# A change to a kernel

A Trainium2 kernel in raw Bass. Each change is traced through the code before it is run; then its result is given, and at the end why.

## The kernel

This version passes the check below. Parts that the changes do not touch are left out, as marked.

~~~python
from contextlib import ExitStack
import concourse.bass as bass
import numpy as np
from concourse import mybir
F32 = mybir.dt.float32
F32R = mybir.dt.float32r
I32 = mybir.dt.int32
ALU = mybir.AluOpType
ACT = mybir.ActivationFunctionType
B, C, T = 64, 32, 512
D, HQ, HK = 128, 32, 8
REP = HQ // HK
PAGES, PSIZE, NPP = 64, 32, 16
L = NPP * PSIZE
RANK, LORAS = 16, 32
CONDS = 16
P = 128
BT = P // C
# ... lines 19 to 25 stand in the diff
NU = B * HK
# ... lines 27 to 34 stand in the diff
TWO_PI = 2.0 * np.pi
C1 = 6.28125
C2 = float(np.float32(1.93500518798828125e-3))
# ... lines 38 to 40 left out
def ge(eng, sem, val):
    if not isinstance(val, int) or val > 0:
        eng.wait_ge(sem, val)
def build(nc, x, cond_row, id_row, bt_row, idx_pages, seq_tok, seq_all, w0, w3, wb, bias,
# ... lines 45 to 47 left out
    with ctx:
        def sb(name, shape, dt=F32):
            return ctx.enter_context(nc.sbuf_tensor(name, shape, dt))
        def rounded(name, region_at, offset, n):
            return nc.alloc_sbuf_tensor_at(name, [P, n], F32R, offset=region_at + 4 * offset)
# ... lines 53 to 70 stand in the diff
            at[0] += n
            assert at[0] <= 2 * KV
# ... lines 73 to 79 left out
        a4 = [inK(BT * HC * RANK).rearrange("p (c n) -> p c n", c=HC) for _ in range(4)]
        b4 = [inK(T) for _ in range(4)]
        hT = [inK(P) for _ in range(4)]
        w0_sb = inK(CONDS * C).rearrange("p (k d) -> p k d", k=CONDS)
        la_sb = inK(LORAS * HC * RANK).rearrange("p (k n) -> p k n", k=LORAS)
        CSZ = 27 * T
        atC = -(-nc.sbuf_base // 32) * 32
        regC = sb("regC", [P, CSZ])
        at[0] = 0
        def inC(n):
            at[0] += n
            assert at[0] <= CSZ
            return regC[:, at[0] - n:at[0]]
        def parts(name, n):
            at[0] += n
            assert at[0] <= CSZ
            return rounded(name, atC, at[0] - n, n)[:, :]
# ... lines 97 to 104 left out
        st_sb = [inC(T) for _ in range(2)]
        sq_sb = inC(T)
        qn_sb = qr_sb[0].rearrange("p (k d) -> p k d", k=4)[:, 0:2, :]
        hmask = qr_sb[0][0:BT * RANK, 2 * P:3 * P]
# ... lines 109 to 120 stand in the diff
        ident = sb("ident", [P, P])
        iota = sb("iota", [P, L])
        rowc = sb("rowc", [P, 1])
        seqt = sb("seqt", [P, NT], I32)
        pos = sb("pos", [P, NT])
# ... lines 126 to 138 stand in the diff
        epsc = sb("epsc", [P, 1])
        nmx = sb("nmx", [P, 4])
        rs = sb("rs", [P, 4])
        rinv = sb("rinv", [P, 4])
        hold = sb("hold", [P, 4])
        S = [ctx.enter_context(nc.psum_tensor(f"S{i}", [P, 1024], F32)) for i in range(2)]
        bank4 = [ctx.enter_context(nc.psum_tensor(f"bank{i}", [P, 512], F32)) for i in range(4, 8)]
        bank = [S[0][:, 0:512], S[0][:, 512:1024], S[1][:, 0:512], S[1][:, 512:1024]] + [b[:, :] for b in bank4]
        pTA, pTB, oP, yP = bank[4:8]
        S0 = 512 - 9 * PSIZE
        scores = [S[i][:, S0:S0 + KW] for i in range(2)]
# ... lines 150 to 156 stand in the diff
        s_hmm, s_hT, s_mm1, s_x2 = sem("s_hmm"), sem("s_hT"), sem("s_mm1"), sem("s_x2")
# ... lines 158 to 164 stand in the diff
        s_vp, s_vc = sem("s_vp"), sem("s_vc")
        s_vst = [sem(f"s_vst{i}") for i in range(2)]
# ... lines 167 to 181 stand in the diff
        block = ctx.enter_context(nc.Block())
        @block.sync
        def _(sp):
            SP = [mybir.EngineType.SP]
            for dst, src in ((seqt[:], seq_tok), (invf, invf_c), (rowc[:], row_c), (qn_sb[:, 0, :], qn), (qn_sb[:, 1, :], kn)):
                sp.dma_start(dst, src).then_inc(s_rope_in, 16)
# ... lines 188 to 195 left out
            def load_tile(i, j):
                sp.dma_start(x_sb[j], x[bass.ds(i * 4 + j, 1)].rearrange("a p n -> p (a n)")).then_inc(s_xin[j], 16)
                _, rows = nc.values_load_multi_w_load_instructions(
# ... lines 199 to 210 left out
                    sp.wait_ge(s_mm1, i * 4 - 3 + j)
                    load_tile(i, j)
# ... lines 213 to 219 stand in the diff
            def load_pages(b, par):
                _, pages = nc.values_load_multi_w_load_instructions(
                    btab[0:1, bass.ds(b * NPP, NPP)], engines=SP, min_val=0, max_val=PAGES - 1)
                for n in range(NPP):
                    sp.dma_start(k_sb[par][:, n, :, :].rearrange("p h t -> p (h t)"),
                                 kT_cache[bass.ds(pages[n], 1)].rearrange("a p n -> p (a n)")).then_inc(s_k[par], 16)
            def load_own(b, par):
                sp.dma_start(k_sb[par][:, NPP, :, :].rearrange("p h t -> p (h t)"),
                             qkT_d[bass.ds(b, 1), :, HK:QKB, :].rearrange("a p e n -> p (a e n)")).then_inc(s_k[par], 16)
# ... lines 229 to 235 stand in the diff
            load_pages(0, 0)
            def store_qk(e, t):
                sp.wait_ge(s_qT, e * NT + t + 1)
                sp.dma_start(qkT_d[t * BT:(t + 1) * BT, :, bass.ds(e, 1), :].rearrange("b p a n -> p b (a n)"),
                             st_sb[t % 2].rearrange("p (b n) -> p b n", b=BT)).then_inc(s_qst[t % 2], 16)
            with sp.Fori(0, (QKB - 2) // 2) as ee:
                for k in range(2):
                    e = ee * 2 + k
                    for t in range(NT):
                        store_qk(e, t)
                        if t == NT - LAG:
                            sp.dma_start(w_raw[k],
                                         wqk[bass.ds(e + 2, 1)].rearrange("a p c n -> p (a c n)")).then_inc(s_w, 16)
            with sp.Fori(QKB - 2, QKB) as e:
                for t in range(NT):
                    store_qk(e, t)
            for j in range(2):
# ... lines 253 to 286 stand in the diff
            PL = [mybir.EngineType.Pool]
            pool.wait_ge(s_small, SMALL)
            pool.wait_ge(s_wts, 2 * WTS)
            def pick(i, j):
                ge(pool, s_hmm, i * 4 - 3 + j)
                _, rows = nc.values_load_multi_w_load_instructions(
                    ids[0:1, bass.ds(i * 16 + 4 * j, BT)], engines=PL, min_val=0, max_val=LORAS - 1)
                for b in range(BT):
                    nc.gpsimd.tensor_copy(a4[j][:, :, b * RANK:(b + 1) * RANK],
                                          la_sb[:, bass.ds(rows[b], 1), :].rearrange("p a (c r) -> p (a c) r", c=HC))\
                        .then_inc(s_pick[j], 1)
            for j in range(4):
                pick(0, j)
            with pool.Fori(1, NT // 4) as i:
                for j in range(4):
                    pick(i, j)
# ... lines 303 to 322 stand in the diff
                qv = qr_sb[t % 4].rearrange("p (h d) -> p h d", h=4)
                for lo, hi in ((0, HD), (HD, 0)):
                    nc.gpsimd.tensor_tensor(qv[:, :, lo:lo + HD], t1_sb[t % 2][:, :, lo:lo + HD],
                                            t2_sb[t % 2][:, :, hi:hi + HD], ALU.add).then_inc(s_qr, 1)
            for t in range(NT):
                add_halves(0, t)
            with pool.Fori(1, QKB) as e:
# ... lines 330 to 351 stand in the diff
                _, cs = nc.values_load_multi_w_load_instructions(
                    cond[0:1, bass.ds(tile * BT, BT)], engines=[mybir.EngineType.Activation], min_val=0, max_val=CONDS - 1)
                for b in range(BT):
                    at = slice(b * C, (b + 1) * C)
                    nc.scalar.copy(dst[at, at], table[at, bass.ds(cs[b], 1), :].rearrange("p a d -> p (a d)")).then_inc(done, 1)
            def tile1a(i, last):
                for j in range(4):
                    act.wait_ge(s_tx1, i * 4 + j + 1)
                    nc.scalar.copy(x1T_sb[j], bank[4 + j]).then_inc(s_x1T, 1)
                    if not last:
                        pick(bd0[j], w0_sb, i * 4 + (4 + j), s_pick0[j])
                for j in range(4):
                    act.wait_ge(s_tx2, i * 4 + j + 1)
                    nc.scalar.copy(x2T_hi[:, :, bass.ds((i * 4 + j) * P, P)],
                                   bank[4 + j].rearrange("p (c n) -> p c n", c=HC)).then_inc(s_x2T, 1)
# ... lines 367 to 373 stand in the diff
                if c == 0:
                    act.wait_ge(s_w, 16 * block + 16)
                at = slice(c * T, (c + 1) * T)
                nc.scalar.copy(w_hi[k][:, at], w_raw[k][:, at]).then_inc(s_whi, 1)
# ... lines 378 to 430 left out
            def split_k(n, u, pair):
                b, h = u // HK % 2, u % HK
# ... lines 433 to 462 stand in the diff
                exps(u, u)
# ... lines 464 to 469 stand in the diff
                for u in range(ROT):
# ... lines 471 to 477 stand in the diff
            def link(ins):
                chain[0] += 1
                ins.then_inc(s_dve, 1)
                dve.wait_ge(s_dve, chain[0])
            def tile1a(i):
                for j in range(4):
                    dve.wait_ge(s_mm0, i * 4 + j + 1)
                    nc.vector.tensor_tensor(x1_sb[j], bank[j], x_sb[j], ALU.add).then_inc(s_x1, 1)
# ... lines 486 to 494 left out
            def x2_low(i):
                for j in range(4):
                    at = bass.ds((i * 4 + j) * P, P)
                    dve.wait_ge(s_x2T, i * 4 + j + 1)
                    nc.vector.tensor_tensor(x2T_lo[:, :, at], bank[4 + j].rearrange("p (c n) -> p c n", c=HC),
                                            x2T_hi[:, :, at].bitcast(F32), ALU.subtract).then_inc(s_x2lo, 1)
            def split_w(block, k, c):
                dve.wait_ge(s_whi, block * HC + (c + 1))
                at = slice(c * T, (c + 1) * T)
                nc.vector.tensor_tensor(w_lo[k][:, at], w_raw[k][:, at], w_hi[k][:, at].bitcast(F32), ALU.subtract)\
                    .then_inc(s_wlo, 1)
# ... lines 506 to 512 stand in the diff
            for k in range(2):
                for c in range(HC):
# ... lines 515 to 534 left out
            for c in range(HC):
                split_w(VB, 0, c)
# ... lines 537 to 543 stand in the diff
                for half, sign in ((0, 1.0), (HD, -1.0)):
                    w = qn_sb[:, k, half:half + HD].unsqueeze(1).to_broadcast([P, NT, HD])
                    nc.vector.tensor_tensor(tabs[:, 2 * k, :, half:half + HD], cos3, w, ALU.mult)
                    last = nc.vector.scalar_tensor_tensor(out=tabs[:, 2 * k + 1, :, half:half + HD], in0=sin3, scalar=sign,
# ... lines 548 to 550 left out
            def rotate(e, t, k):
# ... lines 552 to 556 left out
                for m, dst in ((0, t1_sb), (1, t2_sb)):
                    for h in range(4):
                        last = nc.vector.scalar_tensor_tensor(
# ... lines 560 to 574 left out
            def make_mask(b, par):
                nc.vector.tensor_scalar(mask[par][:, 0:L], iota[:], seqf[:, bass.ds(b, 1)], NEG, ALU.is_ge, ALU.mult)\
                    .then_inc(s_mask, 1)
            def split_k(n, u):
# ... lines 579 to 587 stand in the diff
                    dve.wait_ge(s_mask, b + 1)
# ... lines 589 to 636 stand in the diff
                for u in range(ROT):
                    step(g + 1, u, g)
# ... lines 639 to 645 stand in the diff
                for c in range(4):
                    last = nc.tensor.transpose(dst[:, c * P:(c + 1) * P], src[:, c * P:(c + 1) * P], ident[:])
                return last
            def tile1a(i):
# ... lines 650 to 658 left out
                for j in range(4):
                    pe.wait_ge(s_x1T, i * 4 + j + 1)
                    pe.wait_ge(s_pick[j], i * 4 + 4)
                    for c in range(HC):
                        last = nc.tensor.matmul(bank[4 + j][0:BT * RANK, 0:P], a4[j][:, c, :],
# ... lines 664 to 710 left out
            pe.wait_ge(s_vc, VB * NT)
# ... lines 712 to 715 left out
                block_qk(ee * 2 + 1, 1, False)
                block_qk(ee * 2 + 2, 0, False)
# ... lines 718 to 723 stand in the diff
                    for at in halves:
# ... lines 725 to 778 stand in the diff
                for u in range(ROT, UG):
                    step(g, u, None)
                for u in range(ROT):
# ... lines 782 to 790 stand in the diff
    import concourse.bacc as bacc
# ... lines 792 to 798 left out
    arrays = {
# ... lines 800 to 806 left out
        "w0": np.tile(np.asarray(L0_cond_weights).transpose(1, 0, 2), (BT, 1, 1)),
        "w3": np.tile(np.asarray(L3_cond_weights).transpose(1, 0, 2), (BT, 1, 1)),
        "wb": np.asarray(L1_cond_base_weight).reshape(T, HC, P).transpose(2, 1, 0),
        "bias": np.asarray(L1_cond_base_bias).reshape(1, T),
        "lora_a": lora_a,
# ... lines 812 to 818 stand in the diff
        "v_cache": np.asarray(L2_cond_v_cache).reshape(PAGES * PSIZE, HK * D),
        "ident_c": np.eye(P, dtype=np.float32),
        "iota_c": np.tile(np.arange(L, dtype=np.float32), (P, 1)),
        "row_c": (np.arange(P) % C).astype(np.float32).reshape(P, 1),
        "invf_c": np.tile((1.0 / 10000.0 ** (np.arange(0, D, 2) / D)).astype(np.float32), (P, 1)),
# ... lines 824 to 832 left out
~~~

## The check

Each version is built for the chip and then run in the instruction-level simulator with its race detector on. The run must end, and the outputs must be finite and agree with the reference within bounds. A version can fail by a data race, a semaphore race, a deadlock, NaN or inf, wrong values, a read of memory that it has not written, or a refusal by the build. The simulator fills memory that was never written with NaN and refuses most reads of bytes that still belong to an earlier tile.

## Change 1, to the kernel above

~~~diff
--- before.py
+++ after.py
@@ -19,7 +19,6 @@
 NT = B // BT
 HC = T // P
 KW = (NPP + 1) * PSIZE
-PW = 5 * P
 QKB = HQ // 4 + HK // 4
 VB = HK // 4
 UG = BT * HK
@@ -27,8 +26,10 @@
 SPLIT_AT = 5
 SPLIT_LAG = 4
 LAG = 3
-ROT = 9
-WO_HEADS = [0, 5, 5, 5, 5, 5, 5, 2]
+ROT = 24
+H2 = HQ // 2
+WO_AT = {UG - 2: 0, UG - 1: 2, 0: 4, 1: 6, 2: 8, 3: 11, 4: 14, 5: H2}
+WO_SPLIT = 8
 SCALE = 1.0 / float(np.sqrt(D))
 EPS = 1e-6
 NEG = -1e30
@@ -53,18 +54,27 @@
         def sem(name):
             return ctx.enter_context(nc.semaphore(name))
         qkT_d = nc.dram_tensor("qkT_d", (B, D, QKB, P), F32, kind="Internal").ap()
-        v_d = nc.dram_tensor("v_d", (NT * P, HK * D), F32, kind="Internal").ap()
+        v_d = nc.dram_tensor("v_d", (REP, NT * P, VB, D), F32, kind="Internal").ap()
+        oT_d = nc.dram_tensor("oT_d", (NT, D, BT, T), F32, kind="Internal").ap()
         x2_d = nc.dram_tensor("x2_d", (NT, P, T), F32, kind="Internal").ap()
         atA = -(-nc.sbuf_base // 32) * 32
         regA = sb("regA", [P, HQ * T])
         x2T_hi, x2T_lo = (rounded(f"x2T_{part}", atA, i * HC * NT * P, HC * NT * P)[:, :].rearrange("p (c n) -> p c n", c=HC)
                           for i, part in enumerate(("hi", "lo")))
-        wo_sb = regA[:, :].rearrange("p (h n) -> p h n", h=HQ)
-        KSZ, VSZ = (NPP + 1) * HK * PSIZE, 5 * HK * D
-        KV = KSZ + VSZ
+        WSZ = H2 * T
+        wo_hi, wo_lo = (rounded(f"wo_{part}", atA, i * WSZ, WSZ)[:, :] for i, part in enumerate(("hi", "lo")))
+        wo_raw = regA[:, WSZ:2 * WSZ]
+        KSZ, VSZ, OSZ = (NPP + 1) * HK * PSIZE, 4 * HK * D, VB * D
+        KV = KSZ + VSZ + OSZ
+        atK = -(-nc.sbuf_base // 32) * 32
         regK = sb("regK", [P, 2 * KV])
         k_sb = [regK[:, i * KV:i * KV + KSZ].rearrange("p (s h t) -> p s h t", s=NPP + 1, h=HK) for i in range(2)]
-        v_sb = [regK[:, i * KV + KSZ:(i + 1) * KV].rearrange("p (k n) -> p k n", k=5) for i in range(2)]
+        v_sb = [regK[:, i * KV + KSZ:i * KV + KSZ + VSZ].rearrange("p (k n) -> p k n", k=4) for i in range(2)]
+        vo_sb = [regK[:, i * KV + KSZ + VSZ:(i + 1) * KV] for i in range(2)]
+        wo3_raw = regK[:, 0:WSZ]
+        wo3_lo = rounded("wo3_lo", atK, 0, WSZ)[:, :]
+        o3_raw = [regK[:, KV + i * H2 * P:KV + (i + 1) * H2 * P] for i in range(2)]
+        o3_parts = [rounded(f"o3_{part}", atK, KV + (2 + i) * H2 * P, H2 * P)[:, :] for i, part in enumerate(("hi", "lo"))]
         tabs = regK[:, KV:KV + 4 * NT * D].rearrange("p (k t d) -> p k t d", k=4, t=NT)
         at = [0]
         def inK(n):
@@ -109,12 +119,16 @@
         invf, seqi = qr_sb[0][:, 3 * P:3 * P + D // 2], qr_sb[0][:, 3 * P + D // 2:4 * P].bitcast(I32)
         idxi = qr_sb[1][:, 0:B * 4].bitcast(I32)
         at[0] = 0
-        oT = inC(HQ * P).rearrange("p (h n) -> p h n", h=HQ)
-        p_sb = [inC(PW) for _ in range(4)]
-        pT_sb = [inC(PW) for _ in range(2)]
+        oT_hi, oT_lo = (parts(f"oT_{part}", H2 * P) for part in ("hi", "lo"))
+        o3_hi, o3_lo = ((x, y) for x, y in zip((oT_hi, oT_lo), o3_parts))
+        p_sb = [inC(KW) for _ in range(4)]
+        po_sb = [inC(P) for _ in range(2)]
+        pT_sb = [inC(L) for _ in range(2)]
+        pTo_sb = inC(P)
+        o_st = inC(T)
         x2r = inC(T)
-        x3_sb = inC(T)
         q_sb = [inC(HK * P) for _ in range(2)]
+        xy = [o_st, x2r]
         k_hi, k_lo, q_hi, q_lo = ([parts(f"{name}{i}", n) for i in range(2)]
                                   for name, n in (("k_hi", KW), ("k_lo", KW), ("q_hi", P), ("q_lo", P)))
         mask = [sb(f"mask{i}", [P, KW]) for i in range(2)]
@@ -126,13 +140,13 @@
         seqf = sb("seqf", [P, B])
         HD = D // 2
         ang, turns, red = (regK[:, KV + (i + 4) * NT * HD:KV + (i + 5) * NT * HD] for i in range(3))
-        idx_all = sb("idx_all", [P, B * 4], I32)
+        idx_all = sb("idx_all", [P, (B + 1) * 4], I32)
         idx = [sb(f"idx{i}", [P, 4], I32) for i in range(4)]
         cond = sb("cond", [1, B], I32)
         ids = sb("ids", [1, B], I32)
         btab = sb("btab", [1, B * NPP], I32)
         w3_sb = sb("w3_sb", [P, CONDS, C])
-        bd3 = sb("bd3", [P, P])
+        bd3 = [pT_sb[i][:, 0:P] for i in range(2)]
         ss = sb("ss", [P, 4, 4])
         sd = sb("sd", [P, 4, 4])
         rstd = sb("rstd", [P, 4, 4])
@@ -150,7 +164,7 @@
         s_small, s_rope_in = sem("s_small"), sem("s_rope_in")
         s_wts = sem("s_wts")
         s_xin = [sem(f"s_xin{j}") for j in range(4)]
-        s_ones, s_zero = sem("s_ones"), sem("s_zero")
+        s_ones, s_zero, s_zero3 = sem("s_ones"), sem("s_zero"), sem("s_zero3")
         s_pick = [sem(f"s_pick{j}") for j in range(4)]
         s_pick0 = [sem(f"s_pick0{j}") for j in range(4)]
         s_mm0, s_x1, s_tx1, s_x1T = sem("s_mm0"), sem("s_x1"), sem("s_tx1"), sem("s_x1T")
@@ -158,7 +172,7 @@
         s_tx2, s_x2T = sem("s_tx2"), sem("s_x2T")
         s_x2st = [sem(f"s_x2st{j}") for j in range(4)]
         s_ang, s_sin, s_tab, s_dve = sem("s_ang"), sem("s_sin"), sem("s_tab"), sem("s_dve")
-        s_vz, s_pad, s_idx0 = sem("s_vz"), sem("s_pad"), sem("s_idx0")
+        s_idx0 = sem("s_idx0")
         s_w, s_whi, s_wlo = sem("s_w"), sem("s_whi"), sem("s_wlo")
         s_x2lo = sem("s_x2lo")
         s_khi, s_klo = sem("s_khi"), sem("s_klo")
@@ -167,15 +181,22 @@
         s_pj, s_ss, s_sd, s_rstd = sem("s_pj"), sem("s_ss"), sem("s_sd"), sem("s_rstd")
         s_rot, s_qr, s_tq, s_qT = sem("s_rot"), sem("s_qr"), sem("s_tq"), sem("s_qT")
         s_qst = [sem(f"s_qst{i}") for i in range(2)]
-        s_wo_in, s_idx = sem("s_wo_in"), sem("s_idx")
+        s_wo_in, s_wohi, s_wolo = sem("s_wo_in"), sem("s_wohi"), sem("s_wolo")
+        s_idx = sem("s_idx")
         s_k = [sem(f"s_k{i}") for i in range(2)]
         s_v = [sem(f"s_v{i}") for i in range(2)]
         s_vs = [sem(f"s_vs{i}") for i in range(2)]
-        s_mask, s_qk, s_mx, s_exp = sem("s_mask"), sem("s_qk"), sem("s_mx"), sem("s_exp")
-        s_ri, s_p, s_ta, s_tb = sem("s_ri"), sem("s_p"), sem("s_ta"), sem("s_tb")
-        s_evA, s_evB, s_pv, s_oev = sem("s_evA"), sem("s_evB"), sem("s_pv"), sem("s_oev")
-        s_wo, s_x3, s_bd3, s_l3 = sem("s_wo"), sem("s_x3"), sem("s_bd3"), sem("s_l3")
-        s_out, s_outst, s_x2r = sem("s_out"), sem("s_outst"), sem("s_x2r")
+        s_qhi, s_qp = sem("s_qhi"), sem("s_qp")
+        s_mask, s_qk, s_mx, s_exp, s_ri, s_p = (sem(f"s_{x}") for x in ("mask", "qk", "mx", "exp", "ri", "p"))
+        s_ta, s_tb, s_evA, s_evB = sem("s_ta"), sem("s_tb"), sem("s_evA"), sem("s_evB")
+        s_pv, s_po = sem("s_pv"), sem("s_po")
+        s_ohi, s_oev, s_ost, s_ostst = sem("s_ohi"), sem("s_oev"), sem("s_ost"), sem("s_ostst")
+        s_wo, s_x2r, s_x2y, s_x2yst = sem("s_wo"), sem("s_x2r"), sem("s_x2y"), sem("s_x2yst")
+        s_o3 = [sem(f"s_o3{i}") for i in range(2)]
+        s_xy = [sem(f"s_xy{i}") for i in range(2)]
+        s_o3hi, s_o3lo, s_wo3, s_x3 = sem("s_o3hi"), sem("s_o3lo"), sem("s_wo3"), sem("s_x3")
+        s_bd3 = [sem(f"s_bd3{i}") for i in range(2)]
+        s_l3, s_out, s_outst = sem("s_l3"), sem("s_out"), sem("s_outst")
         SMALL = 16 * 8
         WTS = 16 * 4
         KLOAD = 16 * (NPP + 2)
@@ -213,7 +234,8 @@
             for j in range(VB):
                 for t in range(NT):
                     sp.wait_ge(s_vc, j * NT + t + 1)
-                    sp.dma_start(v_d[t * P:(t + 1) * P, j * T:(j + 1) * T], st_sb[t % 2]).then_inc(s_vst[t % 2], 16)
+                    sp.dma_start(v_d[:, t * P:(t + 1) * P, j, :].rearrange("r p d -> p r d"),
+                                 st_sb[t % 2].rearrange("p (r d) -> p r d", r=REP)).then_inc(s_vst[t % 2], 16)
                 sp.wait_ge(s_vp, (j + 1) * NT)
                 sp.wait_ge(s_w, 16 * (2 + j))
                 sp.dma_start(w_raw[j], wqk[j].rearrange("p c n -> p (c n)")).then_inc(s_w, 16)
@@ -229,7 +251,9 @@
                 sp.dma_start(q_sb[par][:, :],
                              qkT_d[bass.ds(b, 1), :, 0:HK, :].rearrange("a p e n -> p (a e n)")).then_inc(s_k[par], 16)
             def load_own_v(b, par):
-                sp.dma_start(v_sb[par][0:C, 4, :], v_d[bass.ds(b * C, C), :]).then_inc(s_vs[par], 16)
+                for r in range(REP):
+                    sp.dma_start(vo_sb[par][r * C:(r + 1) * C, :],
+                                 v_d[r, bass.ds(b * C, C), :, :].rearrange("p j d -> p (j d)")).then_inc(s_vs[par], 16)
             sp.wait_ge(s_x2T, NT)
             for j in range(4):
                 sp.wait_ge(s_x2st[j], 16 * (NT // 4))
@@ -253,34 +277,63 @@
                 sp.wait_ge(s_qst[j], 16 * QKB * NT // 2)
                 sp.wait_ge(s_vst[j], 16 * VB * NT // 2)
             load_own(0, 0)
-            sp.wait_ge(s_vz, 1)
             load_own_v(0, 0)
             load_pages(1, 1)
             load_own(1, 1)
-            sp.wait_ge(s_vz, 2)
             load_own_v(1, 1)
-            for h in range(4):
-                sp.dma_start(wo_sb[:, h * 8:(h + 1) * 8, :], wo[:, h * 8:(h + 1) * 8, :]).then_inc(s_wo_in, 16)
+            sp.dma_start(wo_raw, wo[0]).then_inc(s_wo_in, 16)
             def group(g, first, last):
-                for k in range(2 if last else 4):
-                    b = g * 4 + (k + 2)
-                    par = k % 2
-                    sp.wait_ge(s_klo, g * UG + HK * (k + 1))
-                    load_pages(b, par)
-                    load_own(b, par)
-                    sp.wait_ge(s_pv, g * UG + HK * (k + 1))
-                    load_own_v(b, par)
-                    if k == 1 and not first:
-                        sp.wait_ge(s_out, g)
-                        sp.dma_start(out[bass.ds(g - 1, 1)].rearrange("a p n -> p (a n)"), x3_sb).then_inc(s_outst, 16)
-                ge(sp, s_outst, g * 16)
-                sp.dma_start(x2r, x2_d[bass.ds(g, 1)].rearrange("a p n -> p (a n)")).then_inc(s_x2r, 16)
+                for k in range(BT):
+                    b = g * BT + (k + 2)
+                    if not (last and k >= 2):
+                        sp.wait_ge(s_klo, g * UG + HK * (k + 1))
+                        load_pages(b, k % 2)
+                        sp.wait_ge(s_qp, g * UG + HK * (k + 1))
+                        load_own(b, k % 2)
+                        sp.wait_ge(s_po, g * (2 * BT) + 2 * (k + 1))
+                        load_own_v(b, k % 2)
+                    sp.wait_ge(s_ost, g * BT + (k + 1))
+                    sp.dma_start(oT_d[bass.ds(g, 1), :, k, :].rearrange("a p n -> p (a n)"), o_st).then_inc(s_ostst, 16)
+                    if last and k == 2:
+                        sp.wait_ge(s_klo, NU - HK)
+                        sp.wait_ge(s_po, NU // 4 - 2)
+                        sp.dma_start(wo3_raw, wo[1]).then_inc(s_wo_in, 16)
+                    if k == 0 and not first:
+                        sp.wait_ge(s_x2y, g)
+                        sp.dma_start(x2_d[bass.ds(g - 1, 1)].rearrange("a p n -> p (a n)"), x2r).then_inc(s_x2yst, 16)
+                    if k == 1:
+                        ge(sp, s_x2yst, g * 16)
+                        sp.dma_start(x2r, x2_d[bass.ds(g, 1)].rearrange("a p n -> p (a n)")).then_inc(s_x2r, 16)
             group(0, True, False)
             with sp.Fori(1, NT - 1) as g:
                 group(g, False, False)
             group(NT - 1, False, True)
-            sp.wait_ge(s_out, NT)
-            sp.dma_start(out[NT - 1], x3_sb).then_inc(s_outst, 16)
+            sp.wait_ge(s_klo, NU)
+            sp.wait_ge(s_po, NU // 4)
+            sp.wait_ge(s_ostst, 16 * B)
+            def load_o(g, i):
+                sp.dma_start(o3_raw[i], oT_d[bass.ds(g, 1)].rearrange("a p b n -> p (a b n)")).then_inc(s_o3[i], 16)
+            def load_xy(g, i):
+                sp.dma_start(xy[i], x2_d[bass.ds(g, 1)].rearrange("a p n -> p (a n)")).then_inc(s_xy[i], 16)
+            def store_out(g, i):
+                sp.wait_ge(s_out, g + 1)
+                sp.dma_start(out[bass.ds(g, 1)].rearrange("a p n -> p (a n)"), xy[i]).then_inc(s_outst, 16)
+            for i in range(2):
+                load_o(i, i)
+            sp.wait_ge(s_x2y, NT)
+            sp.dma_start(x2_d[NT - 1], x2r).then_inc(s_x2yst, 16)
+            sp.wait_ge(s_x2yst, 16 * NT)
+            for i in range(2):
+                load_xy(i, i)
+            with sp.Fori(0, NT // 2 - 1) as gg:
+                for i in range(2):
+                    sp.wait_ge(s_o3lo, gg * 2 + (i + 1))
+                    load_o(gg * 2 + (i + 2), i)
+                    store_out(gg * 2 + i, i)
+                    sp.wait_ge(s_outst, gg * 32 + (16 * i + 16))
+                    load_xy(gg * 2 + (i + 2), i)
+            for i in range(2):
+                store_out(NT - 2 + i, i)
             sp.wait_ge(s_outst, 16 * NT)
         @block.gpsimd
         def _(pool):
@@ -303,20 +356,19 @@
             pool.wait_ge(s_x2T, NT)
             for j in range(4):
                 pool.wait_ge(s_x2st[j], 16 * (NT // 4))
-            nc.gpsimd.memset(v_sb[0][:, 4, :], 0.0).then_inc(s_vz, 1)
             def next_idx(b, k):
                 nc.gpsimd.tensor_copy(idx[k][:], idx_all[:, bass.ds(b * 4, 4)]).then_inc(s_idx, 1)
-            def gather_v(k, par):
-                for m in range(4):
-                    nc.gpsimd.indirect_dma_start(
-                        out=v_sb[par][:, m, :], out_offset=None, in_=v_cache,
-                        in_offset=bass.IndirectOffsetOnAxis(ap=idx[k][:, m:m + 1], axis=0)).then_inc(s_v[par], 16)
+            def gather_v(k, par, m):
+                nc.gpsimd.indirect_dma_start(
+                    out=v_sb[par][:, m, :], out_offset=None, in_=v_cache,
+                    in_offset=bass.IndirectOffsetOnAxis(ap=idx[k][:, m:m + 1], axis=0)).then_inc(s_v[par], 16)
             pool.wait_ge(s_idx0, 1)
             next_idx(0, 0)
             next_idx(1, 1)
             next_idx(2, 2)
             pool.wait_ge(s_idx, 2)
-            gather_v(0, 0)
+            for m in range(4):
+                gather_v(0, 0, m)
             def add_halves(e, t):
                 pool.wait_ge(s_rot, e * NT + t + 1)
                 ge(pool, s_tq, e * NT + t - 3)
@@ -330,22 +382,44 @@
                 for t in range(NT):
                     add_halves(e, t)
             pool.wait_ge(s_tq, QKB * NT)
-            for i in range(4):
-                nc.gpsimd.memset(p_sb[i][:, KW:PW], 0.0).then_inc(s_pad, 1)
-            nc.gpsimd.memset(v_sb[1][:, 4, :], 0.0).then_inc(s_vz, 1)
-            gather_v(1, 1)
-            def group(g, last):
-                for k in range(2 if last else 4):
-                    b = g * 4 + (k + 2)
-                    pool.wait_ge(s_idx, b + 1)
-                    pool.wait_ge(s_pv, g * UG + HK * (k + 1))
-                    if not (last and k == 1):
+            for m in range(4):
+                gather_v(1, 1, m)
+            def split_q(n, u, pair):
+                b, h = u // HK % 2, u % HK
+                if h == 0:
+                    pool.wait_ge(s_k[b], pair * KLOAD + KLOAD)
+                ge(pool, s_qk, n - 1)
+                q = q_sb[b][:, h * P:(h + 1) * P]
+                nc.gpsimd.tensor_tensor(q_hi[u % 2], q, q, ALU.max).then_inc(s_qhi, 1)
+                pool.wait_ge(s_qhi, n + 1)
+                nc.gpsimd.tensor_tensor(q_lo[u % 2], q, q_hi[u % 2].bitcast(F32), ALU.subtract).then_inc(s_qp, 1)
+            def step(g, u):
+                n = g * UG + u
+                fixed = isinstance(n, int)
+                if not (fixed and n + 4 >= NU):
+                    split_q(n + 4, u + 4, g * 2 + (u + 4) // (2 * HK))
+                k, m = (u - 10) // HK, (u - 10) % HK
+                if m < 4 and not (fixed and not 2 <= g * BT + k + 2 < B):
+                    if m == 0:
+                        b = g * BT + (k + 2)
+                        pool.wait_ge(s_idx, b + 1)
+                        pool.wait_ge(s_po, g * (2 * BT) + 2 * (k + 1))
                         next_idx(b + 1, (k + 3) % 4)
-                    gather_v((k + 2) % 4, k % 2)
-            group(0, False)
-            with pool.Fori(1, NT - 1) as g:
-                group(g, False)
-            group(NT - 1, True)
+                    gather_v((k + 2) % 4, k % 2, m)
+            for u in range(4):
+                split_q(u, u, 0)
+            for u in range(ROT):
+                step(0, u)
+            with pool.Fori(0, NT - 1) as g:
+                for u in range(ROT, UG):
+                    step(g, u)
+                for u in range(ROT):
+                    step(g + 1, u)
+            for u in range(ROT, UG):
+                step(NT - 1, u)
+            pool.wait_ge(s_po, NU // 4)
+            for i in range(2):
+                nc.gpsimd.memset(bd3[i], 0.0).then_inc(s_zero3, 1)
         @block.scalar
         def _(act):
             def pick(dst, table, tile, done):
@@ -367,7 +441,7 @@
                     act.dma_start(x2_d[bass.ds(i * 4 + j, 1)].rearrange("a p n -> p (a n)"), x2_sb[j]).then_inc(s_x2st[j], 16)
             act.wait_ge(s_small, SMALL)
             act.wait_ge(s_wts, 2 * WTS)
-            act.wait_ge(s_zero, 5)
+            act.wait_ge(s_zero, 4)
             for j in range(4):
                 pick(bd0[j], w0_sb, j, s_pick0[j])
             def split_w(block, k, c):
@@ -433,30 +507,41 @@
                 if h == 0:
                     act.wait_ge(s_k[b], pair * KLOAD + KLOAD)
                 ge(act, s_qk, n - 1)
-                nc.scalar.copy(k_hi[u % 2].rearrange("p (s t) -> p s t", t=PSIZE), k_sb[b][:, :, h, :])
-                nc.scalar.copy(q_hi[u % 2], q_sb[b][:, h * P:(h + 1) * P]).then_inc(s_khi, 1)
+                nc.scalar.copy(k_hi[u % 2].rearrange("p (s t) -> p s t", t=PSIZE), k_sb[b][:, :, h, :]).then_inc(s_khi, 1)
             def exps(n, u):
                 act.wait_ge(s_mx, n + 1)
-                nc.scalar.activation(p_sb[u % 4][:, 0:KW], p_sb[u % 4][:, 0:KW], ACT.Exp, bias=nmx[:, u % 4:u % 4 + 1],
+                p = p_sb[u % 4]
+                nc.scalar.activation(p, p, ACT.Exp, bias=nmx[:, u % 4:u % 4 + 1],
                                      scale=-1.0, accum_out=rs[:, u % 4:u % 4 + 1]).then_inc(s_exp, 1)
-            def out_head(n, u):
-                act.wait_ge(s_pv, n + 1)
-                b, h = u // HK % BT, u % HK
-                nc.scalar.copy(oT[:, h * REP:(h + 1) * REP, b * C:(b + 1) * C],
-                               oP[:, 0:P].rearrange("p (r s) -> p r s", r=REP)).then_inc(s_oev, 1)
+            def out_heads(g, u):
+                q = (u - 5) // 4
+                act.wait_ge(s_po, g * HK + (q + 1))
+                if q % 2 == 0:
+                    if q == 0:
+                        ge(act, s_wo, g)
+                    b = q // 2
+                    nc.scalar.copy(oT_hi.rearrange("p (r n) -> p r n", n=P)[:, :, b * C:(b + 1) * C],
+                                   oP.rearrange("p (r s) -> p r s", s=C)).then_inc(s_ohi, 1)
+                else:
+                    ge(act, s_ostst, g * (16 * BT) + 16 * (q // 2))
+                    nc.scalar.copy(o_st, oP).then_inc(s_ost, 1)
+            def split_wo(half, h, raw):
+                if h == 0:
+                    act.wait_ge(s_wo_in, 16 * half + 16)
+                at = slice(h * T, (h + 1) * T)
+                nc.scalar.copy(wo_hi[:, at], raw[:, at]).then_inc(s_wohi, 1)
             def step(g, u):
                 n = g * UG + u
-                if not (isinstance(n, int) and n + 4 >= NU):
+                fixed = isinstance(n, int)
+                if not (fixed and n + 4 >= NU):
                     split_k(n + 4, u + 4, g * 2 + (u + 4) // (2 * HK))
                 act.wait_ge(s_ta, n + 1)
                 ge(act, s_pv, n - 1)
-                nc.scalar.copy(pT_sb[u % 2][:, 0:4 * P], pTA).then_inc(s_evA, 1)
-                if not (isinstance(n, int) and n + 2 >= NU):
+                nc.scalar.copy(pT_sb[u % 2], pTA).then_inc(s_evA, 1)
+                if not (fixed and n + 2 >= NU):
                     exps(n + 2, u + 2)
-                if not (isinstance(n, int) and n == 0):
-                    out_head(n - 1, (u - 1) % UG)
-                if u == ROT + 1:
-                    pick(bd3, w3_sb, g, s_bd3)
+                if u % 4 == 1 and not (fixed and n == 1):
+                    out_heads(g, u)
             for u in range(2):
                 split_k(u, u, 0)
             for u in range(2):
@@ -464,6 +549,8 @@
                 split_k(u + 2, u + 2, 0)
             for u in range(ROT):
                 step(0, u)
+                if 0 <= u - WO_SPLIT < H2:
+                    split_wo(0, u - WO_SPLIT, wo_raw)
             with act.Fori(0, NT - 1) as g:
                 for u in range(ROT, UG):
                     step(g, u)
@@ -471,7 +558,23 @@
                     step(g + 1, u)
             for u in range(ROT, UG):
                 step(NT - 1, u)
-            out_head(NU - 1, UG - 1)
+            out_heads(NT - 1, UG + 1)
+            def high(g, i):
+                act.wait_ge(s_o3[i], (g - i) * 8 + 16)
+                ge(act, s_wo3, g - 1)
+                nc.scalar.copy(o3_hi[i].rearrange("p (r b s) -> p b r s", b=BT, s=C),
+                               o3_raw[i].rearrange("p (b r s) -> p b r s", b=BT, s=C)).then_inc(s_o3hi, 1)
+                ge(act, s_l3, g - 1)
+                pick(bd3[i], w3_sb, g, s_bd3[i])
+            act.wait_ge(s_wo, NT)
+            act.wait_ge(s_zero3, 2)
+            high(0, 0)
+            for h in range(H2):
+                split_wo(1, h, wo3_raw)
+            high(1, 1)
+            with act.Fori(1, NT // 2) as gg:
+                for i in range(2):
+                    high(gg * 2 + i, i)
         @block.vector
         def _(dve):
             chain = [0]
@@ -506,7 +609,6 @@
             for j in range(4):
                 nc.vector.memset(bd0[j], 0.0).then_inc(s_zero, 1)
                 nc.vector.memset(hT[j][BT * RANK:BT * RANK + 1, :], 1.0).then_inc(s_ones, 1)
-            nc.vector.memset(bd3[:], 0.0).then_inc(s_zero, 1)
             dve.wait_ge(s_small, SMALL)
             tile1a(0)
             x2_low(0)
@@ -537,7 +639,8 @@
             for i in range(2):
                 nc.vector.memset(mask[i][:, L:KW], 0.0)
             nc.vector.tensor_copy(seqf[:], seqi)
-            nc.vector.tensor_scalar(idx_all[:], idxi, float(PSIZE), rowc[:], ALU.mult, ALU.add).then_inc(s_idx0, 1)
+            nc.vector.memset(idx_all[:, B * 4:], 0.0)
+            nc.vector.tensor_scalar(idx_all[:, 0:B * 4], idxi, float(PSIZE), rowc[:], ALU.mult, ALU.add).then_inc(s_idx0, 1)
             dve.wait_ge(s_sin, 2)
             sin3, cos3 = (trig[k].rearrange("p (t f) -> p t f", t=NT) for k in range(2))
             for k in range(2):
@@ -579,9 +682,7 @@
                 b, h = u // HK % 2, u % HK
                 dve.wait_ge(s_khi, n + 1)
                 nc.vector.tensor_tensor(k_lo[u % 2].rearrange("p (s t) -> p s t", t=PSIZE), k_sb[b][:, :, h, :],
-                                        k_hi[u % 2].rearrange("p (s t) -> p s t", t=PSIZE).bitcast(F32), ALU.subtract)
-                nc.vector.tensor_tensor(q_lo[u % 2], q_sb[b][:, h * P:(h + 1) * P], q_hi[u % 2].bitcast(F32),
-                                        ALU.subtract)\
+                                        k_hi[u % 2].rearrange("p (s t) -> p s t", t=PSIZE).bitcast(F32), ALU.subtract)\
                     .then_inc(s_klo, 1)
             def masked_max(n, u, b):
                 if u % HK == 0:
@@ -589,48 +690,63 @@
                 dve.wait_ge(s_qk, n + 1)
                 nc.vector.memset(hold[:, u % 4:u % 4 + 1], 0.0)
                 nc.vector.tensor_tensor_reduce(
-                    out=p_sb[u % 4][:, 0:KW], in0=scores[u % 2], in1=mask[u // HK % 2][:], scale=-SCALE, scalar=3e38,
+                    out=p_sb[u % 4], in0=scores[u % 2], in1=mask[u // HK % 2][:], scale=-SCALE, scalar=3e38,
                     op0=ALU.add, op1=ALU.min, accum_out=nmx[:, u % 4:u % 4 + 1]).then_inc(s_mx, 1)
-            def normalise(n, u):
+            def inverse(n, u):
                 dve.wait_ge(s_exp, n + 1)
                 nc.vector.reciprocal(rinv[:, u % 4:u % 4 + 1], rs[:, u % 4:u % 4 + 1]).then_inc(s_ri, 1)
+            def normalise(n, u):
                 dve.wait_ge(s_ri, n + 1)
-                nc.vector.tensor_scalar(p_sb[u % 4][:, 0:KW], p_sb[u % 4][:, 0:KW], rinv[:, u % 4:u % 4 + 1], None, ALU.mult)\
-                    .then_inc(s_p, 1)
+                p, j = p_sb[u % 4], u % 4
+                nc.vector.tensor_scalar(po_sb[u // 4 % 2][:, j * C:(j + 1) * C], p[:, L:KW], rinv[:, j:j + 1], None, ALU.mult)
+                nc.vector.tensor_scalar(p[:, 0:L], p[:, 0:L], rinv[:, j:j + 1], None, ALU.mult).then_inc(s_p, 1)
+            def out_low(g, b):
+                dve.wait_ge(s_ohi, g * BT + (b + 1))
+                at = slice(b * C, (b + 1) * C)
+                nc.vector.tensor_tensor(oT_lo.rearrange("p (r n) -> p r n", n=P)[:, :, at], oP.rearrange("p (r s) -> p r s", s=C),
+                                        oT_hi.rearrange("p (r n) -> p r n", n=P)[:, :, at].bitcast(F32), ALU.subtract)\
+                    .then_inc(s_oev, 1)
             def residual(g):
                 dve.wait_ge(s_wo, g + 1)
                 dve.wait_ge(s_x2r, g * 16 + 16)
-                nc.vector.tensor_tensor(x3_sb, yP, x2r, ALU.add).then_inc(s_x3, 1)
-            def finish(g):
-                dve.wait_ge(s_l3, g + 1)
-                nc.vector.tensor_tensor(x3_sb, yP, x3_sb, ALU.add).then_inc(s_out, 1)
+                nc.vector.tensor_tensor(x2r, yP, x2r, ALU.add).then_inc(s_x2y, 1)
+            def split_wo(half, h, lo, raw):
+                dve.wait_ge(s_wohi, half * H2 + h + 1)
+                at = slice(h * T, (h + 1) * T)
+                nc.vector.tensor_tensor(lo[:, at], raw[:, at], wo_hi[:, at].bitcast(F32), ALU.subtract).then_inc(s_wolo, 1)
             def step(g, u, before):
                 n = g * UG + u
-                last = isinstance(n, int)
-                if u % HK == 3 and not (last and n + HK >= NU):
+                fixed = isinstance(n, int)
+                if u % HK == 3 and not (fixed and n + HK >= NU):
                     make_mask(g * BT + (u // HK + 1), (u // HK + 1) % 2)
-                if not (last and n + 2 >= NU):
+                if not (fixed and n + 1 >= NU):
+                    inverse(n + 1, u + 1)
+                if not (fixed and n + 2 >= NU):
                     masked_max(n + 2, u + 2, g * BT + (u + 2) // HK)
-                dve.wait_ge(s_tb, n + 1)
-                ge(dve, s_pv, n - 1)
-                nc.vector.tensor_copy(pT_sb[u % 2][:, 4 * P:PW], pTB[:, 0:P]).then_inc(s_evB, 1)
-                if not (last and n + 1 >= NU):
+                if u % 4 == 3:
+                    dve.wait_ge(s_tb, g * HK + (u // 4 + 1))
+                    ge(dve, s_po, g * HK + u // 4)
+                    nc.vector.tensor_copy(pTo_sb, pTB[:, 0:P]).then_inc(s_evB, 1)
+                if not (fixed and n + 1 >= NU):
                     normalise(n + 1, u + 1)
-                if not (last and n + 4 >= NU):
+                if not (fixed and n + 4 >= NU):
                     split_k(n + 4, u + 4)
-                if before is not None and u == ROT - 2:
+                if u % HK == 5:
+                    out_low(g, u // HK)
+                if before is not None and u == 6:
                     residual(before)
-                if before is not None and u == ROT - 1:
-                    finish(before)
             make_mask(0, 0)
             for u in range(2):
                 split_k(u, u)
             for u in range(2):
                 masked_max(u, u, 0)
                 split_k(u + 2, u + 2)
+            inverse(0, 0)
             normalise(0, 0)
             for u in range(ROT):
                 step(0, u, None)
+                if 0 <= u - WO_SPLIT < H2:
+                    split_wo(0, u - WO_SPLIT, wo_lo, wo_raw)
             with dve.Fori(0, NT - 1) as g:
                 for u in range(ROT, UG):
                     step(g, u, None)
@@ -639,7 +755,32 @@
             for u in range(ROT, UG):
                 step(NT - 1, u, None)
             residual(NT - 1)
-            finish(NT - 1)
+            def low(g, i):
+                dve.wait_ge(s_o3hi, g + 1)
+                nc.vector.tensor_tensor(o3_lo[i].rearrange("p (r b s) -> p b r s", b=BT, s=C),
+                                        o3_raw[i].rearrange("p (b r s) -> p b r s", b=BT, s=C),
+                                        o3_hi[i].rearrange("p (r b s) -> p b r s", b=BT, s=C).bitcast(F32), ALU.subtract)\
+                    .then_inc(s_o3lo, 1)
+            def residual3(g, i):
+                dve.wait_ge(s_wo3, g + 1)
+                dve.wait_ge(s_xy[i], (g - i) * 8 + 16)
+                nc.vector.tensor_tensor(xy[i], bank[i], xy[i], ALU.add).then_inc(s_x3, 1)
+            def finish(g, i):
+                dve.wait_ge(s_l3, g + 1)
+                nc.vector.tensor_tensor(xy[i], bank[2 + i], xy[i], ALU.add).then_inc(s_out, 1)
+            low(0, 0)
+            for h in range(H2):
+                split_wo(1, h, wo3_lo, wo3_raw)
+            low(1, 1)
+            residual3(0, 0)
+            with dve.Fori(0, NT // 2 - 1) as gg:
+                for i in range(2):
+                    low(gg * 2 + (i + 2), i)
+                    residual3(gg * 2 + (i + 1), 1 - i)
+                    finish(gg * 2 + i, i)
+            residual3(NT - 1, 1)
+            for i in range(2):
+                finish(NT - 2 + i, i)
         @block.tensor
         def _(pe):
             def transposes(dst, src):
@@ -718,6 +859,7 @@
             block_qk(QKB - 1, 1, True)
             def score(n, u):
                 pe.wait_ge(s_klo, n + 1)
+                pe.wait_ge(s_qp, n + 1)
                 ge(pe, s_mx, n - 1)
                 halves = (slice(0, 9 * PSIZE), slice(9 * PSIZE, KW))
                 for m, (q, k) in enumerate(((q_hi, k_hi), (q_hi, k_lo), (q_lo, k_hi))):
@@ -725,54 +867,66 @@
                         last = nc.tensor.matmul(scores[u % 2][:, at], q[u % 2], k[u % 2][:, at],
                                                 start=(m == 0), stop=(m == 2))
                 last.then_inc(s_qk, 1)
-            def turn_p(n, u):
+            def turn_p(g, u):
+                n = g * UG + u
                 pe.wait_ge(s_p, n + 1)
                 ge(pe, s_evA, n)
                 transposes(pTA, p_sb[u % 4]).then_inc(s_ta, 1)
-                ge(pe, s_evB, n)
-                nc.tensor.transpose(pTB[:, 0:P], p_sb[u % 4][:, 4 * P:PW], ident[:]).then_inc(s_tb, 1)
-            def values(n, u, pair):
-                b, h = u // HK % 2, u % HK
-                if h == 0:
+                if u % 4 == 3:
+                    ge(pe, s_evB, g * HK + u // 4)
+                    nc.tensor.transpose(pTB[:, 0:P], po_sb[u // 4 % 2], ident[:]).then_inc(s_tb, 1)
+            def values(g, u):
+                n = g * UG + u
+                b, j = u // HK % 2, u % 4
+                if u % HK == 0:
+                    pair = g * 2 + u // (2 * HK)
                     pe.wait_ge(s_v[b], pair * 64 + 64)
-                    pe.wait_ge(s_vs[b], pair * 16 + 16)
+                    ge(pe, s_ost, g * BT + u // HK)
+                elif j == 0:
+                    pe.wait_ge(s_oev, g * BT + (u // HK + 1))
                 pe.wait_ge(s_evA, n + 1)
-                pe.wait_ge(s_evB, n + 1)
-                ge(pe, s_oev, n)
-                for m in range(5):
-                    last = nc.tensor.matmul(oP[:, 0:P], v_sb[b][:, m, h * D:(h + 1) * D], pT_sb[u % 2][:, m * P:(m + 1) * P],
-                                            start=(m == 0), stop=(m == 4))
+                for m in range(4):
+                    last = nc.tensor.matmul(oP[:, j * P:(j + 1) * P], v_sb[b][:, m, u % HK * D:(u % HK + 1) * D],
+                                            pT_sb[u % 2][:, m * P:(m + 1) * P], start=(m == 0), stop=False)
                 last.then_inc(s_pv, 1)
+                if j == 3:
+                    if u % HK == 3:
+                        pe.wait_ge(s_vs[b], (g * 2 + u // (2 * HK)) * 64 + 64)
+                    pe.wait_ge(s_evB, g * HK + (u // 4 + 1))
+                    at = u // 4 % 2 * D
+                    for r in range(4):
+                        rows = slice(r * C, (r + 1) * C)
+                        last = nc.tensor.matmul(oP[:, r * P:(r + 1) * P], vo_sb[b][rows, at:at + D], pTo_sb[rows, :],
+                                                start=False, stop=True)
+                    last.then_inc(s_po, 1)
+            def split_product(dst, o, w, h, first, last):
+                rows, cols = slice(h * P, (h + 1) * P), slice(h * T, (h + 1) * T)
+                for m, (a, c) in enumerate(((0, 0), (0, 1), (1, 0))):
+                    done = nc.tensor.matmul(dst, o[a][:, rows], w[c][:, cols], start=(first and m == 0), stop=(last and m == 2))
+                return done
             def out_proj(g, h0, h1):
                 if h0 == 0:
-                    pe.wait_ge(s_oev, g * UG + UG)
-                    pe.wait_ge(s_wo_in, 64)
+                    pe.wait_ge(s_oev, g * BT + BT)
+                    pe.wait_ge(s_wolo, H2)
                 for h in range(h0, h1):
-                    last = nc.tensor.matmul(yP, oT[:, h, :], wo_sb[:, h, :], start=(h == 0), stop=(h == HQ - 1))
-                if h1 == HQ:
+                    last = split_product(yP, (oT_hi, oT_lo), (wo_hi, wo_lo), h, h == 0, h == H2 - 1)
+                if h1 == H2:
                     last.then_inc(s_wo, 1)
-            def mix3(g):
-                pe.wait_ge(s_x3, g + 1)
-                pe.wait_ge(s_bd3, g * BT + BT)
-                nc.tensor.matmul(yP, bd3[:], x3_sb, start=True, stop=True).then_inc(s_l3, 1)
             def step(g, u, before):
                 n = g * UG + u
                 fixed = isinstance(n, int)
                 if not (fixed and n + 2 >= NU):
                     score(n + 2, u + 2)
-                turn_p(n, u)
-                if before is not None and u < len(WO_HEADS):
-                    h0 = sum(WO_HEADS[:u])
-                    if WO_HEADS[u]:
-                        out_proj(before, h0, h0 + WO_HEADS[u])
-                if before is not None and u == ROT - 1:
-                    mix3(before)
-                if not (fixed and n == 0):
-                    m = (u - 1) % UG
-                    values(n - 1, m, g * 2 + m // (2 * HK) if u else g * 2 - 1)
+                turn_p(g, u)
+                of = g if u >= UG - 2 else before
+                if u in WO_AT and WO_AT[u] < H2 and of is not None:
+                    out_proj(of, WO_AT[u], WO_AT[(u + 1) % UG])
+                if u > 0:
+                    values(g, u - 1)
+                elif not (fixed and n == 0):
+                    values(g - 1, UG - 1)
             score(0, 0)
             score(1, 1)
-            pe.wait_ge(s_pad, 4)
             for u in range(ROT):
                 step(0, u, None)
             with pe.Fori(0, NT - 1) as g:
@@ -782,9 +936,28 @@
                     step(g + 1, u, g)
             for u in range(ROT, UG):
                 step(NT - 1, u, None)
-            values(NU - 1, UG - 1, 2 * NT - 1)
-            out_proj(NT - 1, 0, HQ)
-            mix3(NT - 1)
+            values(NT - 1, UG - 1)
+            out_proj(NT - 1, WO_AT[0], H2)
+            def out_proj3(g, i, first):
+                pe.wait_ge(s_o3lo, g + 1)
+                ge(pe, s_x3, g - 1)
+                for h in range(H2):
+                    if first:
+                        pe.wait_ge(s_wolo, H2 + h + 1)
+                    last = split_product(bank[i], (o3_hi[i], o3_lo[i]), (wo_hi, wo3_lo), h, h == 0, h == H2 - 1)
+                last.then_inc(s_wo3, 1)
+            def mix3(g, i):
+                pe.wait_ge(s_x3, g + 1)
+                pe.wait_ge(s_bd3[i], (g - i) * 2 + BT)
+                nc.tensor.matmul(bank[2 + i], bd3[i], xy[i], start=True, stop=True).then_inc(s_l3, 1)
+            out_proj3(0, 0, True)
+            out_proj3(1, 1, False)
+            mix3(0, 0)
+            with pe.Fori(1, NT // 2) as gg:
+                for i in range(2):
+                    out_proj3(gg * 2 + i, i, False)
+                    mix3(gg * 2 + (i - 1), 1 - i)
+            mix3(NT - 1, 1)
 def kernel(x, itok_B_0_15, itok_B_6_15, itok_Bx16_0_63, itok_B_207_1644, L0_cond_weights, L1_cond_base_weight,
            L1_cond_base_bias, L1_cond_lora_A_w, L1_cond_lora_B_w, L2_cond_Wq, L2_cond_Wk, L2_cond_Wv, L2_cond_Wo,
            L2_cond_q_norm_w, L2_cond_k_norm_w, L2_cond_k_cache, L2_cond_v_cache, L3_cond_weights):
@@ -812,7 +985,7 @@
         "lora_b": np.asarray(L1_cond_lora_B_w).transpose(0, 2, 1),
         "wqk": np.concatenate([blocks(L2_cond_Wq, HK), blocks(L2_cond_Wk, HK // 4)]),
         "wv": blocks(L2_cond_Wv, VB),
-        "wo": np.asarray(L2_cond_Wo).reshape(T, HQ, D).transpose(2, 1, 0),
+        "wo": np.asarray(L2_cond_Wo).reshape(T, 2, H2, D).transpose(1, 3, 2, 0).reshape(2, D, H2 * T),
         "qn": np.repeat(np.asarray(L2_cond_q_norm_w).reshape(1, D), P, axis=0),
         "kn": np.repeat(np.asarray(L2_cond_k_norm_w).reshape(1, D), P, axis=0),
         "kT_cache": np.asarray(L2_cond_k_cache).transpose(0, 3, 2, 1).reshape(PAGES, D, HK * PSIZE),
~~~

### Trace

1. Hunks in order.
- Constants: `ROT = 24`, `H2 = 16`, `WO_AT`, `WO_SPLIT = 8`.
- DRAM and regA/regK: `v_d` reshaped, `oT_d` added, `wo_hi/wo_lo/wo_raw` in regA, `vo_sb`, `wo3_*`, `o3_*` in regK.
- regC: `oT_hi/lo`, `po_sb`, `pTo_sb`, `o_st`, `xy`; `idx_all` widened; `bd3` placed in `pT_sb`.
- Semaphores: `s_qp`, `s_po`, `s_ost`, `s_x2y`, `s_o3` and others added; `s_pad`, `s_vz` removed.
- SP: own V loads in four row groups, `oT_d` stores, a third phase.
- Pool: q split, spread gathers, `bd3` memsets.
- ACT: `out_heads`, `split_wo`, `high`.
- DVE: `po_sb` and `p_sb` normalised separately, `out_low`, `residual`, `low`, `finish`.
- PE: `turn_p`, `values`, `split_product`, `out_proj`, third phase on banks 0 to 3.
- Host: `wo` repacked in two halves.

2. Space. regK: KSZ = 17*8*32 = 4352, VSZ = 4096, OSZ = 256, so KV = 8704. `wo3_raw` takes 8192, inside KV. The `o3` buffers end at KV + 4*2048 = KV + 8192, inside 2*KV. regC runs 4096 (oT), 6272 (p), 6528 (po), 7552 (pT), 7680 (pTo), 8192 (o_st), 8704 (x2r), 10752 (q), 12928 (k parts), 13440 (q parts), against CSZ = 13824. It fits.

3. Does own V match the probabilities? Store r of `v_d` holds column block r of each 512-wide projection, so `vo_sb[r*C:(r+1)*C, at:at+D]` is head 4*(u//4%2)+r. `po_sb[..][:, j*C:(j+1)*C]` holds own-token probabilities of head j, and the transpose puts them in rows j*C. The heads agree. `s_vs` gains 64 per batch and is waited at pair*64+64. Removing the padding memsets is sound because no zero row is read now.

4. `pTo_sb` and `po_sb` reuse. At u = 3 DVE waits `s_tb` >= 1 and `s_po` >= 0, then copies. At u = 7 it waits `s_tb` >= 2 and `s_po` >= 1, so the first own-V products have finished. `po_sb[0]` is rewritten from unit 8, by `normalise` in step 7 after `s_tb` >= 2. Ordered.

5. Can steps 4 to 6 deadlock? PE step 4 issues `values(0,3)`, ending with `s_po` = 1. PE step 5 issues score(7) and turn_p(5), then `values(0,4)` waits `s_oev` >= 1. ACT step 5 needs `s_ta` 6, `s_pv` 4 and `s_mx` 8, all available from work ahead of that wait, then raises `s_ohi`. DVE step 5 runs masked_max(7), normalise(6), split_k(9), then `out_low` raises `s_oev` to 1. PE continues. At u = 9, q = 1, ACT copies `o_st` and raises `s_ost`; PE `values(0,8)` waits `s_ost` >= 1. For g = 1, u = 1, q = -1 gives `s_po` >= 8 and `s_ostst` >= 48, both consistent. No cycle.

6. `oP` traced as a PSUM accumulator. The lines are:
`nc.tensor.matmul(oP[:, j * P:(j + 1) * P], ..., start=(m == 0), stop=False)`
and, after j = 3,
`nc.tensor.matmul(oP[:, r * P:(r + 1) * P], vo_sb[b][rows, at:at + D], pTo_sb[rows, :], start=False, stop=True)`.
`oP` is one [P, 512] fp32 tensor, one 2 KiB bank. Question: are the bits of columns 0 to 383 still set when the own-V products arrive?

7. By hand for units 0 to 3. Unit 0, m = 0 clears the bank's bits, writes columns 0:128 and sets their bits; m = 1 to 3 add. Unit 1, m = 0 has start=True: the Trainium skill's PSUM page states that such a matmul clears the bits of the whole 2 KiB bank over the quadrants written, though not the data. All 128 output partitions are written, so all four quadrants are cleared. Columns 0:128 keep their paged sum with bits clear. Unit 2 does this to 128:256 and unit 3 to 256:384. After unit 3 only columns 384:512 have set bits.

8. The own-V product for r = 0 has start=False and finds clear bits at 0:128, so it overwrites the paged-cache sum instead of adding. The same happens at r = 1 and r = 2; only r = 3 adds. Three of each four KV heads keep only the own-token contribution. Between unit 0 and these products no line reopens those bits: ACT and DVE evacuate only after `s_po`. A middle trip (u = 36 to 39) and the last (u = 124 to 127 of group 15's own numbering reduced to its UG = 32, that is u = 28 to 31) take the same path.

9. Correction to step 8: UG = BT*HK = 32, so valid u runs 0 to 31; the middle example is u = 12 to 15 and the last u = 28 to 31. The behaviour is identical. The old code had all five products of one head in one closed group, so it never met this.

10. Second question on the same lines: the four own-V products use 32-row operands at partitions 0, 32, 64 and 96, and all write one bank. The PSUM page warns that writes from different row tiles to one bank and quadrant can collide unless synchronised. No wait stands between them. Whether the simulator reports this pair is not shown; it remains a possible race beside the certain arithmetic fault.

11. Remaining places. `wo_hi` is rewritten after `s_wo` >= 16. `wo3_raw` loads after `s_klo` >= 504 and `s_po` >= 126, so parity 0 of batch 62 has been consumed; the rest of regK waits for NU = 512 and 128. `o3_raw[i]` reloads follow `s_o3lo`, and `high` waits 16, 32 and so on. `oT_d` is read after `s_ostst` = 1024, and `x2_d` after `s_x2yst` = 256. `idx_all` columns 256:260 are memset before the index at b = 64 could be copied. These close.

12. Weighing. The lost paged contribution occurs on every schedule and is finite: the overwritten region still holds real data, and the following subtraction and projections produce finite numbers. Dropping most of the attention of 24 of 32 query heads should move the output well beyond rounding. The row-tile conflict is the competing outcome if the detector models it. The forecast is wrong values.

Verdict before the run: it gives wrong values (chance of passing: 6 in 100).

### Result

The version was refused by the build.

~~~text
AssertionError: tensor_tensor on nc.gpsimd: max with in0 dt.float32, in1 dt.float32 and out dt.float32r has no Pool-engine datapath: with a floating-point out the Pool engine runs only pow, or add, subtract and mult on floating-point inputs (neuron-cc: NCC_IBIR766 "the Pool engine only supports pow/add/subtract/mult for float TensorTensor", or NCC_IXCG966 / NCC_IXCG083 when in0 is a 32- or 64-bit integer); use nc.vector.tensor_tensor
  line 1003, in kernel: build(nc, **aps)
  line 338, in build: @block.gpsimd
  line 410, in _: split_q(u, u, 0)
  line 393, in split_q: nc.gpsimd.tensor_tensor(q_hi[u % 2], q, q, ALU.max).then_inc(s_qhi, 1)
~~~

## Trying a fix

The message refuses `ALU.max` from float32 into float32r on Pool, where float output allows only pow, add, subtract and mult. The change moved the rounding of `q_hi` from `nc.scalar.copy` to that operation in `split_q`. The next line's subtract is allowed; no other printed Pool line uses max. One repair is an engine that rounds by a legal copy, with a count for Pool. ACT held this copy before, so `s_khi` can cover both highs while Pool keeps the low part. Behind the refusal stand the faults of trace steps 7, 8 and 10. Only the first paged product in `oP` may have start set, so the other heads keep their bits. The four own-V products, on different row tiles of one bank, each need a wait for the one before.

~~~diff
--- before.py
+++ after.py
@@ -187,5 +187,5 @@
         s_v = [sem(f"s_v{i}") for i in range(2)]
         s_vs = [sem(f"s_vs{i}") for i in range(2)]
-        s_qhi, s_qp = sem("s_qhi"), sem("s_qp")
+        s_own, s_qp = sem("s_own"), sem("s_qp")
         s_mask, s_qk, s_mx, s_exp, s_ri, s_p = (sem(f"s_{x}") for x in ("mask", "qk", "mx", "exp", "ri", "p"))
         s_ta, s_tb, s_evA, s_evB = sem("s_ta"), sem("s_tb"), sem("s_evA"), sem("s_evB")
@@ -391,6 +391,5 @@
                 ge(pool, s_qk, n - 1)
                 q = q_sb[b][:, h * P:(h + 1) * P]
-                nc.gpsimd.tensor_tensor(q_hi[u % 2], q, q, ALU.max).then_inc(s_qhi, 1)
-                pool.wait_ge(s_qhi, n + 1)
+                pool.wait_ge(s_khi, n + 1)
                 nc.gpsimd.tensor_tensor(q_lo[u % 2], q, q_hi[u % 2].bitcast(F32), ALU.subtract).then_inc(s_qp, 1)
             def step(g, u):
@@ -508,5 +507,6 @@
                     act.wait_ge(s_k[b], pair * KLOAD + KLOAD)
                 ge(act, s_qk, n - 1)
-                nc.scalar.copy(k_hi[u % 2].rearrange("p (s t) -> p s t", t=PSIZE), k_sb[b][:, :, h, :]).then_inc(s_khi, 1)
+                nc.scalar.copy(k_hi[u % 2].rearrange("p (s t) -> p s t", t=PSIZE), k_sb[b][:, :, h, :])
+                nc.scalar.copy(q_hi[u % 2], q_sb[b][:, h * P:(h + 1) * P]).then_inc(s_khi, 1)
             def exps(n, u):
                 act.wait_ge(s_mx, n + 1)
@@ -888,5 +888,5 @@
                 for m in range(4):
                     last = nc.tensor.matmul(oP[:, j * P:(j + 1) * P], v_sb[b][:, m, u % HK * D:(u % HK + 1) * D],
-                                            pT_sb[u % 2][:, m * P:(m + 1) * P], start=(m == 0), stop=False)
+                                            pT_sb[u % 2][:, m * P:(m + 1) * P], start=(j == 0 and m == 0), stop=False)
                 last.then_inc(s_pv, 1)
                 if j == 3:
@@ -894,9 +894,14 @@
                         pe.wait_ge(s_vs[b], (g * 2 + u // (2 * HK)) * 64 + 64)
                     pe.wait_ge(s_evB, g * HK + (u // 4 + 1))
+                    pe.wait_ge(s_pv, n + 1)
                     at = u // 4 % 2 * D
                     for r in range(4):
                         rows = slice(r * C, (r + 1) * C)
+                        if r > 0:
+                            pe.wait_ge(s_own, g * (3 * HK) + (3 * (u // 4) + r))
                         last = nc.tensor.matmul(oP[:, r * P:(r + 1) * P], vo_sb[b][rows, at:at + D], pTo_sb[rows, :],
                                                 start=False, stop=True)
+                        if r < 3:
+                            last.then_inc(s_own, 1)
                     last.then_inc(s_po, 1)
             def split_product(dst, o, w, h, first, last):
~~~

The refused operation is gone; `s_khi` keeps one increment per unit, and `score` still waits for `s_qp`. In `oP` one start clears the bank, each later head overwrites clear columns first, and own-V adds. `s_own` gains three per four units, 24 per group, matching its waits. The risk is the check's view of start and stop over one bank, or an unseen fault in the long third phase. A pass is somewhat more likely than not. Chance of passing: 62 in 100.

The patched version stopped with an error in the simulator.

~~~text
RuntimeError: I-13305: start=False matmul into bank6 outside an open accumulation group in that PSUM bank (none started, already stopped, or the data belongs to another group): missing start=True?
~~~

### A second try, on top of the first

The Pool refusal is gone; the message now concerns bank6, which is `oP`, in lines that the first try patched, so that patch fell short. It prints no line. One product fits it: the own-V product for r = 1 follows a stop=True in the same bank. Starting each head again would clear the earlier heads' bits, as trace steps 7 and 8 show. One repair is to supply one group that opens over all 512 columns and closes once after the four own-V products. A zero [P, P] operand against `iota`, which is [P, 512] and constant, does both and adds nothing.

~~~diff
--- before.py
+++ after.py
@@ -134,4 +134,5 @@
         mask = [sb(f"mask{i}", [P, KW]) for i in range(2)]
         ident = sb("ident", [P, P])
+        nil = sb("nil", [P, P])
         iota = sb("iota", [P, L])
         rowc = sb("rowc", [P, 1])
@@ -639,4 +640,5 @@
             for i in range(2):
                 nc.vector.memset(mask[i][:, L:KW], 0.0)
+            nc.vector.memset(nil[:], 0.0)
             nc.vector.tensor_copy(seqf[:], seqi)
             nc.vector.memset(idx_all[:, B * 4:], 0.0)
@@ -886,7 +888,9 @@
                     pe.wait_ge(s_oev, g * BT + (u // HK + 1))
                 pe.wait_ge(s_evA, n + 1)
+                if j == 0:
+                    nc.tensor.matmul(oP, nil[:], iota[:], start=True, stop=False)
                 for m in range(4):
                     last = nc.tensor.matmul(oP[:, j * P:(j + 1) * P], v_sb[b][:, m, u % HK * D:(u % HK + 1) * D],
-                                            pT_sb[u % 2][:, m * P:(m + 1) * P], start=(j == 0 and m == 0), stop=False)
+                                            pT_sb[u % 2][:, m * P:(m + 1) * P], start=False, stop=False)
                 last.then_inc(s_pv, 1)
                 if j == 3:
@@ -899,9 +903,9 @@
                         rows = slice(r * C, (r + 1) * C)
                         if r > 0:
-                            pe.wait_ge(s_own, g * (3 * HK) + (3 * (u // 4) + r))
-                        last = nc.tensor.matmul(oP[:, r * P:(r + 1) * P], vo_sb[b][rows, at:at + D], pTo_sb[rows, :],
-                                                start=False, stop=True)
-                        if r < 3:
-                            last.then_inc(s_own, 1)
+                            pe.wait_ge(s_own, g * UG + (u - 3 + r))
+                        nc.tensor.matmul(oP[:, r * P:(r + 1) * P], vo_sb[b][rows, at:at + D], pTo_sb[rows, :],
+                                         start=False, stop=False).then_inc(s_own, 1)
+                    pe.wait_ge(s_own, n + 1)
+                    last = nc.tensor.matmul(oP, nil[:], iota[:], start=False, stop=True)
                     last.then_inc(s_po, 1)
             def split_product(dst, o, w, h, first, last):
~~~

Every product into `oP` now falls inside one group that spans the bank, and `s_po` rises only with its closing product, so ACT and DVE read a closed bank. `s_own` now gains four per four units, 512 in all, which its waits match. The added 512 bytes per partition fit in what the smaller regK and the removed `bd3` tile freed. The main risk is a fault in the later, not yet simulated phases, such as the third. Chance of passing: 68 in 100.

The patched version passed the check.

The run confirms that the build accepts the patched version and that the simulator's outputs meet the bounds; it was not run on a chip. The refusal is cured. Given up are Pool's share of q's high part and the overlap of the own-V products. The message names no product and lists "already stopped" beside two other causes, so which product it met is not shown. The lines that load `iota` are left out, so that it is constant rests on the printed lines, none of which writes it. The 512-column opener, the closer and the `s_own` waits may exceed the need; no run tested them singly.

## Why change 1 failed

The message supplies the deciding rule: what Pool's `tensor_tensor` may run depends on the operation together with the dtypes. A maximum of q with itself looks like a plain copy, but it is judged as max. The kernel before the change was protected because ScalarE made `q_hi` with a copy and VectorE subtracted for `q_lo`.

The first try's run met a second rule, this time of the simulator. For matmuls issued as here, it accepts start=False only inside an accumulation group that is open in the bank. The change set stop=True on each of the four own-V products, so the first of them closes the group before r = 1 arrives. That r = 1 was the product refused is inferred. The PSUM page says that the last-matmul flag has no effect on the chip, and a product without the first flag overwrites where the bit is clear and adds where it is set. So with the first try's single start the sums would come out right there, and the second try's opener and closer only satisfy the simulator's account of groups. Formerly each head had one group of five products, started at m == 0 and stopped at m == 4, and nothing followed the stop.

On a chip. The build refuses this version, so no program exists and nothing reaches a chip.

The trace in hindsight. No step tested the operands and operation of `split_q`. Step 1 noted only "Pool: q split", and no later step took up `ALU.max`; its legality on Pool was assumed. The printed line showed the engine and the operation, and step 2 counted the q parts without asking about their `float32r` type. The printed Pool `tensor_tensor` of the earlier kernel, in `add_halves`, uses `ALU.add`, so max was new there.

Steps 6 to 8 name a fault in the starts that no run tested: the build refused the change first, and both tries removed the separate starts. By the whole-bank clearing of step 7 it would lose three paged sums of each four. Step 6 also quoted `stop=True` inside the loop over r but asked only about the bits, not whether the group was still open for r = 1.

Step 10's possible row-tile conflict was not run either. The patched version has a wait between the own-V products.

Step 8's unit numbers for the middle and the last trip were wrong, as step 9 corrected. Step 12 weighed only wrong values and the row-tile conflict, never a refusal by the build, so its forecast of wrong values was false.

To carry over. When a change moves elementwise work to Pool, check the ALU operation together with the input and output dtypes of each new `tensor_tensor` before tracing its semaphores. By the message, max with a floating-point output is refused there. Where several products share one PSUM bank, follow stop as well as start: the simulator refuses a start=False product issued as here unless a group is still open there, while on the chip the starts, not the stops, clear the bits.
